# Plain and causal attention blocks with tree-gated feed-forward over eight sequences

A Trainium2 kernel in raw Bass, and a series of changes to it. Each change is traced through the code, then its result is given.

The kernel runs 16 phases, a plain and a causal attention pass for each of eight sequences. Each phase has 64 slots, and in every slot each engine issues its `core` work plus the finishing and preparing steps that the tables place there. The tensor engine computes scores `LEAD` slots ahead into `ps_max`; the vector engine reduces them to row maxima and transposes these into `shift_rows`, and DMAs copy them into `SHIFT_ROW` of `q_stack`, so that the second score product in `ps_key` comes out shifted. The scalar engine exponentiates it into `probs`, the tensor engine mixes values into `ps_out`, and projections and transposes pass through `ps_work`. Order comes from explicit semaphores: every engine keeps its own `Count`, and `take` makes the tensor engine wait for the last reader of a `ps_work` bank.

## The inputs

The reference program's inputs, by name, type and shape:

~~~text
L0_attn_a_x: float32 [8, 512, 256]
L0_attn_a_qkv_w: float32 [768, 256]
L0_attn_a_qkv_b: float32 [768]
L0_attn_a_out_w: float32 [256, 256]
L0_attn_a_out_b: float32 [256]
L0_attn_b_Wq: float32 [256, 256]
L0_attn_b_Wk: float32 [256, 256]
L0_attn_b_Wv: float32 [256, 256]
L0_attn_b_Wo: float32 [256, 256]
L0_ffn_Wq: float32 [256, 256]
L0_ffn_routers: float32 [255, 256]
L0_ffn_leaf_keys: float32 [256, 256]
L0_ffn_leaf_values: float32 [256, 256]
L0_ffn_Wout_w: float32 [256, 256]
L0_ffn_Wout_b: float32 [256]
~~~

## The kernel

This version passes the check below. Parts that the changes do not touch are left out, as marked.

~~~python
from contextlib import ExitStack
import numpy as np
import concourse.bass as bass
from concourse import mybir
F32 = mybir.dt.float32
BF16 = mybir.dt.bfloat16
ALU = mybir.AluOpType
ACT = mybir.ActivationFunctionType
AX_X = mybir.AxisListType.X
P = 128
BATCH, T, D = 8, 512, 256
HEADS = 16
DH = D // HEADS
PAIRS = DH // 2
TILES = T // P
KC = D // P
LEVELS = 8
LEAVES = 2 ** LEVELS
NODES = LEAVES - 1
EPS = 1e-5
THETA = 10000.0
SCALE = float(DH) ** -0.5
MASKED = -1e30
DMA = 16
GROUP = 4
GROUPS = HEADS // GROUP
COLS = 32
BLOCKS = P // COLS
VALUE = DH + 1
QUERY_PARTS = (0, 0, 0, 1, 1, 2)
KEY_PARTS = (0, 1, 2, 0, 1, 0)
SPLITS = len(QUERY_PARTS)
SPLIT_ROWS = SPLITS * DH
SHIFT_ROW = SPLIT_ROWS
STACK_ROWS = SPLIT_ROWS + 1
STEPS = GROUPS * TILES
SLOTS = STEPS * GROUP
GROUP_SLOTS = SLOTS // GROUPS
LEAD = 24
SHIFT_LAG = 2
MIX_LAG = 8
OUT_LAG = MIX_LAG + 1
TURN_LAG = MIX_LAG + 5
RING = 4
SCORE_BANKS = 3
PHASES = 2 * BATCH
AHEAD = 3
FINISH = (
    ("bias_input", 0, (), 1), ("bias_input", 1, (), 3),
    ("turn_attended", 0, (13,), 14), ("turn_attended", 1, (14,), 15),
    ("project_out", 0, (18, 19), 20), ("moments", 0, (), 21),
    ("project_out", 1, (21, 22), 23), ("moments", 1, (), 23), ("spread", 0, (), 24),
    ("normalize", 0, (), 27), ("normalize", 1, (), 28),
    ("turn_normed", 0, (30,), 31), ("turn_normed", 1, (31,), 32),
# ... lines 55 to 59 left out
PREPARE = (
# ... lines 61 to 66 left out
PREPARE_PLAIN = PREPARE + (
# ... lines 68 to 72 left out
PREPARE_CAUSAL = PREPARE + (
    ("products_k", 0, (), 4), ("products_k", 1, (), 4), ("products_k", 2, (), 7), ("products_k", 3, (), 7),
    ("rotate_k", 0, (), 10), ("rotate_k", 1, (), 11), ("high_k", 0, (), 11), ("high_k", 1, (), 12),
    ("products_q", 0, (), 12), ("products_q", 1, (), 12), ("products_q", 2, (), 14), ("products_q", 3, (), 14),
    ("rest_k", 0, (), 12), ("rest_k", 1, (), 13), ("middle_k", 0, (), 13), ("middle_k", 1, (), 14),
    ("low_k", 0, (), 16), ("low_k", 1, (), 16), ("rotate_q", 0, (), 18), ("rotate_q", 1, (), 19),
    ("high_q", 0, (), 19), ("high_q", 1, (), 20), ("rest_q", 0, (), 20), ("rest_q", 1, (), 21),
    ("middle_q", 0, (), 21), ("middle_q", 1, (), 22), ("low_q", 0, (), 22), ("low_q", 1, (), 23),
)
PREPARE_FIRST = (
    ("moments", 0), ("spread", 0), ("normalize", 0), ("moments", 1), ("spread", 1), ("normalize", 1),
    ("turn_normed", 0), ("turn_normed", 1), ("heads_k", 0), ("heads_k", 1), ("high_k", 0), ("heads_q", 0),
    ("high_k", 1), ("heads_q", 1), ("rest_k", 0), ("rest_k", 1), ("middle_k", 0), ("high_q", 0), ("middle_k", 1),
    ("high_q", 1), ("low_k", 0), ("low_k", 1), ("rest_q", 0), ("rest_q", 1), ("middle_q", 0), ("middle_q", 1),
    ("low_q", 0), ("low_q", 1), ("values", 0), ("values", 1),
)
FINISH_LAST = (
    ("turn_attended", 0), ("turn_attended", 1), ("project_out", 0), ("moments", 0), ("spread", 0),
    ("project_out", 1), ("normalize", 0), ("moments", 1), ("spread", 1), ("normalize", 1), ("turn_normed", 0),
# ... lines 92 to 96 left out
LEAF_LEVELS = ((0, 1, 2, 3), (4, 5), (6,), (7,), (7,))
BANK_STEPS = ("turn_attended", "project_out", "turn_normed", "gates", "turn_leaves", "mix", "heads_k", "heads_q",
              "values")
PLAIN_DMAS, CAUSAL_DMAS = 2 * SPLITS, 4 * SPLITS
EVENTS = (
# ... lines 102 to 108 left out
def causal(n):
    return n >= PHASES - AHEAD or (n >= AHEAD and n % 2 == AHEAD % 2)
def element(n):
    if n >= PHASES - AHEAD:
        return n - PHASES + BATCH
    return n if n < AHEAD else (n - AHEAD) // 2 + (0 if causal(n) else AHEAD)
def alone(n):
    return n < 0 or n >= PHASES
def tiles(i, n):
    return range(2 * i, 2 * i + 2) if alone(n) else range(TILES)
def ready_late(m):
    return m in (1, AHEAD, PHASES - 1)
def work_of(n):
    if n > 0:
        yield from ((slots, slot, step, i, n - 1) for step, i, slots, slot in FINISH)
    for m in range(max(n + 1, 1), min(n + 3, PHASES)):
        for step, i, slots, slot in PREPARE_CAUSAL if causal(m) else PREPARE_PLAIN:
            slots, slot = [(max(at, 0) if ready_late(m) else at) + SLOTS * (m - 1 - n) for at in slots], \
                (max(slot, 0) if ready_late(m) else slot) + SLOTS * (m - 1 - n)
            if 0 <= slot < SLOTS:
                yield slots, slot, step, i, m
def schedule(n):
    due = {}
    for _, slot, step, i, m in sorted(work_of(n), key=lambda w: w[1]):
        due.setdefault(slot, []).append((step, i, m))
    return due
def matmul_schedule(n):
    due = {}
    for slots, _, step, i, m in sorted(work_of(n), key=lambda w: w[1]):
        for part, slot in enumerate(slots):
            due.setdefault(slot, []).append((step, i, m, part))
    return due
def score_unit(n, slot):
    n, unit = n + (slot + LEAD) // SLOTS, (slot + LEAD) % SLOTS
    return n, unit, unit // 16, unit % 16 // TILES, unit % TILES
def score_bank(n, unit):
    return (unit + n % 2) % SCORE_BANKS
def units_since(n, unit):
    before = [(p, u) for p in (n - 1, n) for u in range(SLOTS) if (p, u) < (n, unit)]
    return next(i for i, (p, u) in enumerate(reversed(before)) if score_bank(p, u) == score_bank(n, unit))
def shift_due(n, unit):
    return unit % 16 == SHIFT_LAG and 16 < n * SLOTS + unit < PHASES * SLOTS + 16
def out_due(n, slot):
    if slot % GROUP_SLOTS == (GROUP_SLOTS - GROUP + TURN_LAG) % GROUP_SLOTS and (n > 0 or slot >= TURN_LAG):
        return (slot // GROUP_SLOTS - (1 if TURN_LAG >= GROUP else 0)) % GROUPS
    return None
def work_banks():
    uses = [(step, i, 0, -1) for step, i in PREPARE_FIRST if step in BANK_STEPS]
    for n in range(PHASES + 1):
        for slot in range(-LEAD if n == 0 else 0, SLOTS if n < PHASES else 0):
            if slot >= 0:
                if out_due(n, slot) is not None:
                    uses.append(("turn_out", n, slot))
                uses += [(step, i, m, n) for step, i, m, part in matmul_schedule(n).get(slot, ()) if part == 0]
    uses.append(("turn_out", PHASES, 0))
    uses += [(step, i, PHASES - 1, PHASES) for step, i in FINISH_LAST if step in BANK_STEPS]
    return {use: at % 2 for at, use in enumerate(uses)}
class Count:
    def __init__(self):
        self.n = dict.fromkeys(EVENTS, 0)
        self.last_read = {}
    def add(self, event, times=1):
        self.n[event] += times
    def some(self, event, back=0):
        return self.n[event] > back
    def of(self, event, back=0):
        return self.n[event] - back
    def next(self, event):
        self.add(event)
        return self.of(event)
def build(nc, x, w, out):
    with ExitStack() as ctx:
        def sb(name, shape, dt=F32):
            return ctx.enter_context(nc.sbuf_tensor(name, shape, dt))
        def bank(name, shape):
            return ctx.enter_context(nc.psum_tensor(name, shape, F32))
        def sem(name):
            return ctx.enter_context(nc.semaphore(name))
# ... lines 187 to 205 left out
        def values_of(s):
            return v_flat[s][:, 0:TILES * HEADS * VALUE].rearrange("p (t h d) -> p t h d", t=TILES, h=HEADS)
# ... lines 208 to 221 left out
        def tiles_of(i):
            return scratch[:, i, :].rearrange("p (t n) -> p t n", t=TILES)
        def halves_of(i):
            return scratch[:, i, :].rearrange("p (c n) -> p c n", c=2)
        def staged(i, n):
            room = (x_kept, x_causal)[i // 2][:, 2 * (i % 2):2 * (i % 2) + 2, :].rearrange("p t n -> p (t n)")
            return room[:, 0:KC * n].rearrange("p (k n) -> p k n", k=KC)
        normed_block, tanh_gates, leaf_probs = tiles_of(0), tiles_of(0), [tiles_of(1), tiles_of(2)]
        raw = dict(k=halves_of(0), q=halves_of(3))
        by_cos, by_sin = halves_of(1), halves_of(2)
        normed_heads = tiles_of(4)
        def rest_of(which, m):
            return halves_of(1) if which == "q" and not causal(m) else halves_of(4)
        ps_max = [bank(f"ps_max{i}", [P, T]) for i in range(SCORE_BANKS)]
        ps_key = [bank(f"ps_key{i}", [P, T]) for i in range(2)]
        ps_out = bank("ps_out", [P, T])
        ps_work = [bank(f"ps_work{i}", [P, T]) for i in range(2)]
        bank_of = {use: ps_work[i] for use, i in work_banks().items()}
        def by_tile(bank):
            return bank[:, :].rearrange("p (t n) -> p t n", t=2)
        def by_head(bank):
            return bank[:, :].rearrange("p (q j c) -> p q j c", q=TILES, j=GROUP)
        on = {name: sem(name) for name in EVENTS}
        first_loaded = sem("first_loaded")
        fold_loaded = sem("fold_loaded")
        rest_loaded = sem("rest_loaded")
# ... lines 248 to 254 left out
        FIRST = ("a_k", "a_q", "a_v", "a_k_bias", "a_q_bias", "a_v_bias")
        FOLD = ("ffn_q", "routers", "leaf_values", "ffn_o", "ffn_bias")
        REST = ("a_o", "b_q", "b_k", "b_v", "b_o", "a_o_bias", "cosine", "sine")
        block = ctx.enter_context(nc.Block())
        def load_weight(eng, name, loaded):
# ... lines 260 to 270 left out
            else:
                at = FOLD.index(name)
                dst, src = staged(at, w[name].shape[1]), by_rows(w[name])
            eng.dma_start(dst, src).then_inc(loaded, DMA)
        def program(core, steps, opening, closing):
            def phase(n):
                due = schedule(n)
                for slot in range(SLOTS):
                    core(n, slot)
                    for step, i, m in due.get(slot, ()):
                        if step in steps:
                            steps[step](m, i, n, bank_of.get((step, i, m, n)))
            for step, i in PREPARE_FIRST:
                if step in steps:
                    steps[step](0, i, -1, bank_of.get((step, i, 0, -1)))
            opening()
            for n in range(PHASES):
                phase(n)
            closing()
            for step, i in FINISH_LAST:
                if step in steps:
                    steps[step](PHASES - 1, i, PHASES, bank_of.get((step, i, PHASES - 1, PHASES)))
        def stream(m, n):
            if n >= m:
                return x_causal if causal(m) else x_plain
            return x_in if not causal(m) else x_moved if m < PHASES - 1 else x_plain
        def kept(m):
            return x_kept if m < PHASES - 2 else x_moved if m < PHASES - 1 else x_plain
        @block.sync
        def _(sp):
            count = Count()
            def one(tensor, e):
                return tensor[e].rearrange("(t p) d -> p t d", p=P)
            def load_x(m):
                if count.some("normed"):
                    sp.wait_ge(on["normed"], count.of("normed"))
                    sp.nop(nofuse=True)
                sp.dma_start(x_in[:, :, :], one(x, element(m))).then_inc(on["x_loaded"], DMA)
            def load_again(m):
                if count.some("x_ready"):
                    sp.wait_ge(on["x_ready"], count.of("x_ready"))
                    sp.nop(nofuse=True)
                sp.dma_start(x_again[:, :, :], one(x, element(m))).then_inc(on["x_again"], DMA)
            def send_shift(n, slot):
                n, unit, g, _, _ = score_unit(n, slot)
                if not shift_due(n, unit):
                    return
                n, g = (n, g - 1) if g else (n - 1, GROUPS - 1)
                sp.wait_ge(on["shift_row"], count.next("shift_row"))
                sp.nop(nofuse=True)
                sent = on["shift_sent0"] if g % 2 == 0 else on["shift_sent1"]
                row = q_stack[n % 2][SHIFT_ROW:STACK_ROWS, GROUP * g:GROUP * (g + 1), :]
                row = row.rearrange("o j (t b q) -> o (j t) b q", t=TILES, b=BLOCKS)
                for b in range(BLOCKS):
                    sp.dma_start(row[:, :, b, :], shift_rows[g % 2][COLS * b:COLS * b + GROUP * TILES, :])\
                      .then_inc(sent, DMA)
            def core(n, slot):
                send_shift(n, slot)
                if slot == 0:
                    if n > 0:
                        count.add("keyed_full", SLOTS)
                    else:
                        load_x(1)
                if slot == 10 and n + 2 < PHASES and not causal(n + 2):
                    load_x(n + 2)
                if slot == 40 and not causal(n):
                    load_again(n)
            def stack(m, which, part):
                dst = (q_stack if which == "q" else k_stack)[m % 2]
                held = on["stacked0"] if m % 2 == 0 else on["stacked1"]
                for r, holds in enumerate(QUERY_PARTS if which == "q" else KEY_PARTS):
                    if holds == part and causal(m):
                        for c in range(2):
                            rows = slice(r + SPLITS * PAIRS * c, r + SPLITS * PAIRS * (c + 1), SPLITS)
                            sp.dma_start(dst[rows, :, :], parts[which][part][:, c, :]).then_inc(held, DMA)
                    elif holds == part:
                        sp.dma_start(dst[r:SPLIT_ROWS:SPLITS, :, :], parts[which][part][:, :, :]).then_inc(held, DMA)
# ... lines 348 to 359 left out
            def stack_middle(which):
                def step(m, i, n, bank):
                    count.add("middle")
                    if i == 1:
                        sp.wait_ge(on["middle"], count.of("middle"))
                        sp.nop(nofuse=True)
                        stack(m, which, 1)
                return step
            def stack_low(which):
                def step(m, i, n, bank):
                    count.add("low")
                    if i == 1:
                        sp.wait_ge(on["low"], count.of("low"))
                        sp.nop(nofuse=True)
                        stack(m, which, 2)
                return step
            def normalize(m, i, n, bank):
                count.add("normed")
            def move():
                sp.wait_ge(on["x_ready"], count.of("x_ready"))
                sp.nop(nofuse=True)
                sp.wait_ge(on["normed"], count.of("normed"))
                sp.nop(nofuse=True)
                if count.some("kept"):
                    sp.wait_ge(on["kept"], count.of("kept") * DMA)
                    sp.nop(nofuse=True)
                sp.dma_start(x_moved[:, :, :], x_plain[:, :, :]).then_inc(on["moved"], DMA)
                count.add("moved")
            def keep():
                sp.wait_ge(on["x_ready"], count.of("x_ready"))
                sp.nop(nofuse=True)
                sp.wait_ge(on["moved"], count.of("moved") * DMA)
                sp.nop(nofuse=True)
                sp.dma_start(x_kept[:, :, :], x_moved[:, :, :]).then_inc(on["kept"], DMA)
                count.add("kept")
            def project_out(m, i, n, bank):
                count.add("x_ready")
                if i == 1 and causal(m) and n < PHASES - AHEAD:
                    keep()
                    move()
# ... lines 400 to 404 left out
                    move()
                if causal(m) and (i == 1 or alone(n)):
                    sp.wait_ge(on["x_ready"], count.of("x_ready"))
                    sp.nop(nofuse=True)
                    some = tiles(i, n)
                    sp.dma_start(one(out, element(m))[:, some[0]:some[-1] + 1, :],
                                 x_causal[:, some[0]:some[-1] + 1, :]).then_inc(on["stored"], DMA)
                    count.add("stored")
            def opening():
                for slot in range(-LEAD, 0):
                    send_shift(0, slot)
            def closing():
                pass
            sp.sem_inc(on["stored"], DMA)
            count.add("stored")
            load_x(0)
            for name in FIRST:
                load_weight(sp, name, first_loaded)
            for name in FOLD:
                load_weight(sp, name, fold_loaded)
# ... lines 425 to 433 left out
        def _(pool):
# ... lines 435 to 444 left out
            pool.affine_select(out=ident[:, :], in_=ident[:, :], compare_op=ALU.not_equal, fill=1.0, base=0,
                               pattern=[[-1, P]], channel_multiplier=1).then_inc(constants, 1)
            pool.affine_select(out=mask_b[:, T - P:], in_=mask_b[:, T - P:], compare_op=ALU.is_ge, fill=MASKED, base=0,
                               pattern=[[-1, P]], channel_multiplier=1).then_inc(constants, 1)
            ones = parts["k"][2][0:HEADS, 0, :]
            pool.memset(ones, 1.0).then_inc(ones_made, 1)
            pool.wait_ge(ones_made, 1)
            for s in range(2):
                pool.dma_start(k_stack[s][SHIFT_ROW:STACK_ROWS, :, :], ones).then_inc(ones_set, DMA)
            def core(n, slot):
                step, r = slot // 4, slot % 4
                if r == 3:
                    count.add("exp_done", GROUP)
                    if causal(n):
                        kb = step % TILES
                        tile = probs[step % RING][:, :, P * kb:P * kb + P]
                        pool.wait_ge(on["exp_done"], count.of("exp_done"))
                        pool.nop(nofuse=True)
                        pool.affine_select(out=tile, in_=tile, compare_op=ALU.is_ge, fill=0.0, base=0,
                                           pattern=[[0, GROUP], [1, P]], channel_multiplier=-1)\
                            .then_inc(on["causal_done"], 1)
            def add_bias(dst, i, bias):
                two = dst[:, 2 * i:2 * i + 2, :]
                row = wide_bias[bias][:, :].unsqueeze(1).broadcast_to([P, 2, D])
                pool.tensor_tensor(two, two, row, ALU.add).then_inc(on["biased"], 1)
            def bias_input(m, i, n, bank):
                if not causal(m):
                    if i == 0:
                        pool.wait_ge(on["x_again"], count.next("x_again") * DMA)
                        pool.nop(nofuse=True)
                    add_bias(x_again, i, "a_o_bias")
            def spread_step(m, i, n, bank):
                pool.wait_ge(on["variance"], count.next("variance"))
                pool.nop(nofuse=True)
                some = slice(tiles(i, n)[0], tiles(i, n)[-1] + 1)
                pool.tensor_tensor(rstd[:, some], variance[:, some], minus_half[:, some], ALU.pow)\
                    .then_inc(on["rstd"], 1)
            def normalize(m, i, n, bank):
                count.add("normed")
            def products(which):
                def step(m, i, n, bank):
# ... lines 486 to 488 left out
                    if i % 2 == 0:
                        pool.wait_ge(on["raw_ready"], count.next("raw_ready"))
                        pool.nop(nofuse=True)
                    if i == 0 and count.some("rotated"):
# ... lines 493 to 498 left out
            def heads(m, i, n, bank):
                if not causal(m):
                    count.add("raw_ready")
            def rotate(m, i, n, bank):
                if causal(m):
                    count.add("rotated")
            def low_part(which):
                def step(m, i, n, bank):
                    if m == 0 and which == "k" and i == 0:
                        pool.wait_ge(ones_set, 2 * DMA)
                    pool.wait_ge(on["middle"], count.next("middle"))
                    pool.nop(nofuse=True)
                    pool.tensor_tensor(parts[which][2][:, i, :], rest_of(which, m)[:, i, :], parts[which][1][:, i, :],
                                       ALU.subtract).then_inc(on["low"], 1)
                return step
            def opening():
                pool.wait_ge(rest_loaded, DMA * len(REST))
            def closing():
                pass
            program(core, dict(bias_input=bias_input, spread=spread_step, normalize=normalize,
                                            heads_k=heads, heads_q=heads,
                                            products_k=products("k"), products_q=products("q"),
                                            rotate_k=rotate, rotate_q=rotate, low_k=low_part("k"),
                                            low_q=low_part("q")), opening, closing)
        @block.scalar
        def _(act):
            count = Count()
            act.wait_ge(first_loaded, DMA * len(FIRST))
            def core(n, slot):
                step, j = slot // GROUP, slot % GROUP
                kb = step % TILES
                q0 = P * kb if causal(n) else 0
                if j == 0:
                    if count.some("mixed_done", RING - 1):
                        act.wait_ge(on["mixed_done"], count.of("mixed_done", RING - 1))
                    count.add("mixed_done")
                act.wait_ge(on["keyed_full"], count.next("keyed_full"))
                act.activation(probs[step % RING][:, j, q0:T], ps_key[slot % 2][:, 0:T - q0], ACT.Exp,
                               scale=SCALE).then_inc(on["exp_done"], 1)
                ended = (GROUP_SLOTS - GROUP + OUT_LAG) % GROUP_SLOTS
                if slot % GROUP_SLOTS == ended and (n > 0 or slot >= GROUP_SLOTS):
                    copy_out((slot // GROUP_SLOTS - 1) % GROUPS, OUT_LAG // GROUP)
            def copy_out(g, begun):
                act.wait_ge(on["mixed_done"], count.of("mixed_done", begun))
                act.activation(out_raw[g % 2][:, :], ps_out[:, :], ACT.Copy).then_inc(on["out_ready"], 1)
            def opening():
                pass
            def closing():
                copy_out(GROUPS - 1, 0)
            def turn(m, i, n, bank):
                act.wait_ge(on["turned_full"], count.next("turned_full"))
                dst = turned_heads if n < m else turned_block
                act.activation(dst[:, :, 2 * P * i:2 * P * i + 2 * P],
                               bank[:, :].rearrange("p (k n) -> p k n", k=KC), ACT.Copy).then_inc(on["turned"], 1)
            def gates(m, i, n, bank):
                act.wait_ge(on["gates_full"], count.next("gates_full"))
                act.activation(tanh_gates[:, 2 * i:2 * i + 2, 0:NODES], by_tile(bank)[:, :, 0:NODES], ACT.Tanh,
                               scale=0.5).then_inc(on["gates"], 1)
            def heads(which):
                def step(m, i, n, bank):
                    act.wait_ge(on["heads_full"], count.next("heads_full"))
                    dst = raw[which][:, i, :]
                    if causal(m):
                        act.activation(dst, bank[:, :], ACT.Copy).then_inc(on["raw_ready"], 1)
                    else:
                        act.activation(dst, bank[:, :], ACT.Identity,
                                       bias=head_bias[f"a_{which}_bias"][:, i:i + 1]).then_inc(on["raw_ready"], 1)
                    count.add("raw_ready")
                return step
            def high_part(which):
                def step(m, i, n, bank):
                    if causal(m):
                        act.wait_ge(on["rotated"], count.next("rotated"))
                    else:
                        act.wait_ge(on["raw_ready"], count.of("raw_ready"))
                    act.activation(parts[which][0][:, i, :], raw[which][:, i, :], ACT.Copy).then_inc(on["high"], 1)
                return step
            def middle_part(which):
                def step(m, i, n, bank):
                    act.wait_ge(on["rest"], count.next("rest"))
                    act.activation(parts[which][1][:, i, :], rest_of(which, m)[:, i, :], ACT.Copy)\
                       .then_inc(on["middle"], 1)
                return step
            def values(m, i, n, bank):
                count.add("values_full")
                if causal(m):
                    act.wait_ge(on["values_full"], count.of("values_full"))
                    act.activation(values_of(m % 2)[:, 2 * i:2 * i + 2, :, 0:DH],
                                   by_tile(bank).rearrange("p t (h d) -> p t h d", h=HEADS), ACT.Copy)\
                       .then_inc(on["values_ready"], 1)
# ... lines 589 to 593 left out
        def _(dve):
            count = Count()
            def largest(n, slot):
                n, unit, g, j, qt = score_unit(n, slot)
                if n < PHASES:
                    keys = P * (qt + 1) if causal(n) else T
                    dve.wait_ge(on["scores_full"], count.next("scores_full"))
                    src, dst = ps_max[score_bank(n, unit)][:, 0:keys], neg_max[g % 2][:, TILES * j + qt:TILES * j + qt + 1]
                    if causal(n):
# ... lines 603 to 609 left out
                if shift_due(n, unit):
                    h = (g + 1) % 2
                    sent = on["shift_sent0"] if h == 0 else on["shift_sent1"]
                    dve.wait_ge(on["max_done"], count.of("max_done", SHIFT_LAG + 1 if n < PHASES else 0))
                    if count.some(f"shift_sent{h}"):
                        dve.wait_ge(sent, count.of(f"shift_sent{h}") * DMA)
                    count.add(f"shift_sent{h}", BLOCKS)
                    dve.transpose(shift_rows[h][:, :], neg_max[h][:, :]).then_inc(on["shift_row"], 1)
            def divide(g, bank):
                turned = by_head(bank)
                if count.some("attended"):
                    dve.wait_ge(on["attended"], count.of("attended"))
                count.add("attended")
                dve.wait_ge(on["out_turned"], count.next("out_turned"))
                dve.reciprocal(inverse[:, :, :], turned[:, :, :, DH]).then_inc(on["inverse_done"], 1)
                dve.wait_ge(on["inverse_done"], count.next("inverse_done"))
                dst = attended[:, :, GROUP * DH * g:GROUP * DH * (g + 1)].rearrange("p q (j d) -> p q j d", j=GROUP)
                dve.tensor_tensor(dst, turned[:, :, :, 0:DH],
                                  inverse[:, :, :].unsqueeze(3).broadcast_to([P, TILES, GROUP, DH]), ALU.mult)\
                   .then_inc(on["attended"], 1)
            def core(n, slot):
                largest(n, slot)
                if out_due(n, slot) is not None:
                    divide(out_due(n, slot), bank_of["turn_out", n, slot])
            def opening():
                dve.wait_ge(constants, 6)
                dve.wait_ge(fold_loaded, DMA * len(FOLD))
                dve.wait_ge(fold_full, 1)
                for c in range(KC):
                    dve.tensor_copy(gate_w[:, c, 0:NODES], ps_max[c][:, 0:NODES]).then_inc(folded, 1)
                    dve.tensor_tensor(leaf_w[:, c, :], ps_key[c][:, 0:D], attended[:, 0, :], ALU.add)\
                       .then_inc(leaf_sum, 1)
                dve.wait_ge(leaf_sum, KC)
                dve.tensor_scalar(leaf_w[:, :, :], leaf_w[:, :, :], 2.0 ** -LEVELS, None, ALU.mult).then_inc(folded, 1)
                for slot in range(-LEAD, 0):
                    largest(0, slot)
            def closing():
                divide(GROUPS - 1, bank_of["turn_out", PHASES, 0])
            def add(m, i, bank, src):
                two = slice(2 * i, 2 * i + 2)
                dst = x_causal if causal(m) else x_plain
                dve.wait_ge(on["added_full"], count.next("added_full"))
                dve.tensor_tensor(dst[:, two, :], by_tile(bank), src[:, two, :], ALU.add).then_inc(on["x_ready"], 1)
                count.add("x_ready")
            def project_out(m, i, n, bank):
                if i == 0 and causal(m):
                    dve.wait_ge(on["kept"], count.of("kept") * DMA)
                    dve.wait_ge(on["stored"], count.next("stored") * DMA)
                elif not causal(m):
                    dve.wait_ge(on["biased"], count.next("biased"))
                    if i == 0 and count.some("moved"):
                        dve.wait_ge(on["moved"], count.of("moved") * DMA)
# ... lines 662 to 665 left out
            def mix(m, i, n, bank):
                add(m, i, bank, stream(m, n))
                if i == 1 and m < 2:
                    count.add("moved")
                    count.add("kept", m)
            def moments_step(m, i, n, bank):
                src = stream(m, n)
                if src is x_in and i == 0:
                    dve.wait_ge(on["x_loaded"], count.next("x_loaded") * DMA)
                elif src is x_moved and i == 0:
                    dve.wait_ge(on["moved"], count.of("moved") * DMA)
                elif n >= m or m == PHASES - 1:
                    dve.wait_ge(on["x_ready"], count.of("x_ready"))
                for t in (2 * i, 2 * i + 1):
                    last = dve.bn_stats(moments[:, t, :], src[:, t, :])
                last.then_inc(on["moments_done"], 1)
                count.add("moments_done")
            def spread_step(m, i, n, bank):
                dve.wait_ge(on["moments_done"], count.of("moments_done"))
                dve.nop(nofuse=True)
                some = tiles(i, n)
                for t in some:
                    last = dve.bn_aggr(spread[:, t, :], moments[:, t, :])
                last.then_inc(on["spread_done"], 1)
                dve.wait_ge(on["spread_done"], count.next("spread_done"))
                some = slice(some[0], some[-1] + 1)
                dve.tensor_scalar(variance[:, some], spread[:, some, 1], EPS, None, ALU.add)\
                   .then_inc(on["variance"], 1)
            def normalize(m, i, n, bank):
                src = stream(m, n)
                if i == 0 or alone(n):
                    dve.wait_ge(on["rstd"], count.next("rstd"))
                if i == 0:
                    if n < m and count.some("low"):
# ... lines 700 to 746 left out
            def rest_part(which):
                def step(m, i, n, bank):
                    dve.wait_ge(on["high"], count.next("high"))
                    if which == "q" and causal(m):
                        dve.wait_ge(on["low"], count.of("low"))
                    dve.tensor_tensor(rest_of(which, m)[:, i, :], raw[which][:, i, :], parts[which][0][:, i, :],
                                      ALU.subtract).then_inc(on["rest"], 1)
                    count.add("rest")
                return step
            def low_step(m, i, n, bank):
                count.add("low")
            def values(m, i, n, bank):
                dst = values_of(m % 2)[:, 2 * i:2 * i + 2, :, 0:DH]
                src = by_tile(bank).rearrange("p t (h d) -> p t h d", h=HEADS)
# ... lines 761 to 774 left out
        def _(pe):
            count = Count()
            def take(bank, event):
                if bank.name in count.last_read:
                    read, n = count.last_read[bank.name]
                    pe.wait_ge(on[read], count.of(read, count.n[read] - n))
                count.add(event)
                count.last_read[bank.name] = event, count.n[event]
            pe.wait_ge(constants, 6)
            pe.wait_ge(first_loaded, DMA * len(FIRST))
            def scores(n, unit, g, j, qt):
                if unit == 0:
                    held = on["stacked0"] if n % 2 == 0 else on["stacked1"]
# ... lines 788 to 796 left out
                pe.matmul(dst[:, 0:keys], q_stack[n % 2][0:SPLIT_ROWS, h, P * qt:P * qt + P],
                          k_stack[n % 2][0:SPLIT_ROWS, h, 0:keys], start=True, stop=True).then_inc(on["scores_full"], 1)
            def ahead(n, slot):
                n, unit, g, j, qt = score_unit(n, slot)
                if n < PHASES:
                    scores(n, unit, g, j, qt)
            def by_key(n, slot):
                step, j = slot // GROUP, slot % GROUP
                g, kb = step // TILES, step % TILES
                q0 = P * kb if causal(n) else 0
                if kb == 0 and j == 0:
                    sent = on["shift_sent0"] if g % 2 == 0 else on["shift_sent1"]
                    count.add(f"shift_sent{g % 2}", BLOCKS)
                    pe.wait_ge(sent, count.of(f"shift_sent{g % 2}") * DMA)
                if count.some("exp_done", 1):
                    pe.wait_ge(on["exp_done"], count.of("exp_done", 1))
                count.add("exp_done")
                h = GROUP * g + j
                pe.matmul(ps_key[slot % 2][:, 0:T - q0], k_stack[n % 2][0:STACK_ROWS, h, P * kb:P * kb + P],
                          q_stack[n % 2][0:STACK_ROWS, h, q0:T], start=True, stop=True).then_inc(on["keyed_full"], 1)
            def mixed(n, step, begun):
                g, kb = step // TILES, step % TILES
                q0 = P * kb if causal(n) else 0
                if causal(n):
                    pe.wait_ge(on["causal_done"], count.next("causal_done"))
                else:
                    pe.wait_ge(on["exp_done"], count.of("exp_done", begun))
# ... lines 824 to 834 left out
                last.then_inc(on["mixed_done"], 1)
            def turn_out(g, begun, bank):
                pe.wait_ge(on["out_ready"], count.of("out_ready", begun))
                take(bank, "attended")
                for qt in range(TILES):
                    last = pe.transpose(bank[:, P * qt:P * qt + P], out_raw[g % 2][:, P * qt:P * qt + P], ident[:, :])
                last.then_inc(on["out_turned"], 1)
            def core(n, slot):
                ahead(n, slot)
                if out_due(n, slot) is not None:
                    turn_out(out_due(n, slot), 1, bank_of["turn_out", n, slot])
                by_key(n, slot)
                if slot % GROUP == MIX_LAG % GROUP:
                    step = (slot - MIX_LAG) // GROUP
                    if step >= 0:
                        mixed(n, step, MIX_LAG - GROUP + 1)
                    elif n > 0:
                        mixed(n - 1, step + STEPS, MIX_LAG - GROUP + 1)
            def opening():
                pe.wait_ge(fold_loaded, DMA * len(FOLD))
                for c in range(KC):
                    for k in range(KC):
                        pe.matmul(ps_max[c][:, 0:NODES], staged(0, D)[:, k, P * c:P * c + P], staged(1, NODES)[:, k, :],
                                  start=(k == 0), stop=(k == KC - 1))
                for c in range(KC):
                    for k in range(KC):
                        last = pe.matmul(ps_key[c][:, 0:D], staged(2, D)[:, k, P * c:P * c + P], staged(3, D)[:, k, :],
                                         start=(k == 0), stop=(k == KC - 1))
                last.then_inc(fold_full, 1)
                pe.wait_ge(folded, KC + 1)
                pe.wait_ge(ones_set, 2 * DMA)
                for slot in range(-LEAD, 0):
                    ahead(0, slot)
            def closing():
                for late in range(MIX_LAG // GROUP):
                    step = STEPS - MIX_LAG // GROUP + late
                    mixed(PHASES - 1, step, SLOTS - GROUP * (step + 1))
                turn_out(GROUPS - 1, 0, bank_of["turn_out", PHASES, 0])
            def turn_tiles(src, i, bank):
                take(bank, "turned")
                for k in range(KC):
                    for t in range(2):
                        last = pe.transpose(by_tile(bank)[:, k, P * t:P * t + P], src[:, 2 * i + t, P * k:P * k + P],
                                            ident[:, :])
                last.then_inc(on["turned_full"], 1)
            def turn_attended(m, i, n, bank, parts):
                pe.wait_ge(on["attended"], count.of("attended"))
                turn_tiles(attended, i, bank)
            def turn_normed(m, i, n, bank, parts):
                pe.wait_ge(on["normed"], count.next("normed"))
                turn_tiles(normed_heads if n < m else normed_block, i, bank)
            def turn_leaves(m, i, n, bank, parts):
                if i == 0 or alone(n):
                    count.add("level_done", LEVELS + 1)
                    pe.wait_ge(on["level_done"], count.of("level_done"))
                turn_tiles(leaf_probs[(LEVELS - 1) % 2], i, bank)
            def rows(turned, weight, i, bank, width, read, parts, full):
                if 0 in parts:
                    pe.wait_ge(on["turned"], count.of("turned"))
                    take(bank, read)
                for t in parts:
# ... lines 896 to 901 left out
            def project_out(m, i, n, bank, parts):
                rows(turned_block, weights["b_o" if causal(m) else "a_o"], i, bank, D, "x_ready", parts, "added_full")
            def gates(m, i, n, bank, parts):
                rows(turned_block, gate_w, i, bank, NODES, "gates", parts, "gates_full")
            def mix(m, i, n, bank, parts):
                rows(turned_block, leaf_w, i, bank, D, "x_ready", parts, "added_full")
            def values(m, i, n, bank, parts):
                rows(turned_heads, weights["b_v" if causal(m) else "a_v"], i, bank, D, "values_ready", parts, "values_full")
            def heads(which):
                def step(m, i, n, bank, parts):
                    weight = weights[("b_" if causal(m) else "a_") + which]
                    if 0 in parts:
                        pe.wait_ge(on["turned"], count.of("turned"))
                        take(bank, "raw_ready")
                    for k in parts:
# ... lines 917 to 939 left out
def by_pairs(weight):
    inner = weight.shape[1:]
    return np.moveaxis(weight.reshape((HEADS, PAIRS, 2) + inner), (0, 1, 2), (2, 1, 0)).reshape((D,) + inner)
def by_dims(weight):
    inner = weight.shape[1:]
    return np.moveaxis(weight.reshape((HEADS // 2, 2, DH) + inner), (0, 1, 2), (2, 0, 1)).reshape((D,) + inner)
def rope_tables():
    rates = np.float32(THETA) ** (-(np.float32(2.0) * np.arange(PAIRS, dtype=np.float32)) / np.float32(DH))
    angles = np.repeat(rates.astype(np.float32), HEADS)[:, None] * np.arange(T, dtype=np.float32)[None, :]
    return np.cos(angles).astype(np.float32), np.sin(angles).astype(np.float32)
def kernel(**inputs):
# ... lines 951 to 966 left out
    w = {n[3:]: nc.dram_tensor(n, v.shape, F32, kind="ExternalInput").ap() for n, v in arrays.items()}
    out = nc.dram_tensor("out", (BATCH, T, D), F32, kind="ExternalOutput").ap()
# ... lines 969 to 971 left out
~~~

## The check

Each version is built for the chip and then run in the instruction-level simulator with its race detector on. The run must end, and the outputs must be finite and agree with the reference within bounds. A version can fail by a data race (a PSUM bank conflict among them), a semaphore race, a deadlock, NaN or inf, wrong values, a read of memory that it has not written, or a refusal by the build. The simulator fills memory that was never written with NaN and refuses most reads of bytes that still belong to an earlier tile.

## Change 1, to the kernel above

~~~diff
--- before.py
+++ after.py
@@ -42,7 +42,8 @@
 OUT_LAG = MIX_LAG + 1
 TURN_LAG = MIX_LAG + 5
 RING = 4
-SCORE_BANKS = 3
+SCORE_BANKS = 2
+WORK_BANKS = 3
 PHASES = 2 * BATCH
 AHEAD = 3
 FINISH = (
~~~

The change lowers `SCORE_BANKS` from 3 to 2, so that scores rotate over two `ps_max` banks, and defines `WORK_BANKS`, which nothing shown reads yet. Two things are to be checked: whether the `max_done` wait before each score matmul covers the bank's last reader where consecutive phases meet, and whether that tighter wait leaves the tensor and vector engines free of a circular wait.

`score_bank` is `(unit + n % 2) % SCORE_BANKS`. With two banks, unit 63 of an even phase lies in bank 1, and unit 0 of the odd phase after it in (0 + 1) % 2 = 1 again; leaving an odd phase, both lie in bank 0. `units_since` walks back through the same function, so it gives 0 at unit 0 of a phase, 2 at unit 1 and 1 at every other unit. A `max_done` wait set back by 0 asks for every earlier unit, 63 included. `largest` reads `ps_max[score_bank(n, unit)]`, so that unit is the bank's last reader.

Unit 0 of phase 1 is issued by `ahead` at slot 40 of phase 0. It waits for the `largest` of unit 63, which opens the vector engine's `core` at slot 39. That needs `scores_full` from slot 39 and work of slots up to 38, such as `divide` at slot 25 behind `turn_out` at slot 25. Scalar work up to slot 38 needs `keyed_full` only up to that slot. The tensor engine has issued all of it, so no wait points forward. `opening` indexes `ps_max[c]` for c = 0 and 1, and both exist.

Verdict: it passes the check.

Result: the version passed the check.

## Change 2, on top of change 1

~~~diff
--- before.py
+++ after.py
@@ -143,7 +143,7 @@
     n, unit = n + (slot + LEAD) // SLOTS, (slot + LEAD) % SLOTS
     return n, unit, unit // 16, unit % 16 // TILES, unit % TILES
 def score_bank(n, unit):
-    return (unit + n % 2) % SCORE_BANKS
+    return unit % SCORE_BANKS
 def units_since(n, unit):
     before = [(p, u) for p in (n - 1, n) for u in range(SLOTS) if (p, u) < (n, unit)]
     return next(i for i, (p, u) in enumerate(reversed(before)) if score_bank(p, u) == score_bank(n, unit))
@@ -236,7 +236,7 @@
         ps_max = [bank(f"ps_max{i}", [P, T]) for i in range(SCORE_BANKS)]
         ps_key = [bank(f"ps_key{i}", [P, T]) for i in range(2)]
         ps_out = bank("ps_out", [P, T])
-        ps_work = [bank(f"ps_work{i}", [P, T]) for i in range(2)]
+        ps_work = [bank(f"ps_work{i}", [P, T]) for i in range(WORK_BANKS)]
         bank_of = {use: ps_work[i] for use, i in work_banks().items()}
         def by_tile(bank):
             return bank[:, :].rearrange("p (t n) -> p t n", t=2)
~~~

The change makes `score_bank` depend on `unit` alone and allocates `WORK_BANKS` banks for `ps_work`, while `work_banks` still deals out two. Two things are to be checked: whether `units_since` and `largest` follow the new `ps_max` rotation across the boundary between phases, and whether `ps_max`, `ps_key`, `ps_out` and `ps_work` together fit the eight PSUM banks.

`score_bank` is now `unit % SCORE_BANKS`, which alternates 0 and 1. A phase has 64 units, so unit 63 lies in bank 1 and unit 0 of the next phase in bank 0. `units_since(n, 0)` passes over unit 63 of the phase before and stops at unit 62, giving 1, as for every other unit. In the version it starts from it gave 0 there. A `max_done` wait set back by 1 asks for the reduction of unit 62, the last reader of bank 0, while unit 63 occupies the other bank. `largest` picks its source with `ps_max[score_bank(n, unit)]`, so writer and reader follow one rotation.

Each bank is `[P, T]` in `F32`, 512 × 4 = 2048 bytes a partition. The Trainium skill's page on PSUM gives eight banks of 2 KiB. `ps_max` takes 2, `ps_key` 2, `ps_out` 1 and `ps_work` 3, which is exactly eight. `work_banks` ends in `at % 2`, so `bank_of` names only `ps_work[0]` and `ps_work[1]`. The third bank is neither written nor read, and each `take` keeps its reader.

Verdict: it passes the check.

Result: the version passed the check.

## Change 3, on top of change 2

~~~diff
--- before.py
+++ after.py
@@ -163,7 +163,7 @@
                 uses += [(step, i, m, n) for step, i, m, part in matmul_schedule(n).get(slot, ()) if part == 0]
     uses.append(("turn_out", PHASES, 0))
     uses += [(step, i, PHASES - 1, PHASES) for step, i in FINISH_LAST if step in BANK_STEPS]
-    return {use: at % 2 for at, use in enumerate(uses)}
+    return {use: at % WORK_BANKS for at, use in enumerate(uses)}
 class Count:
     def __init__(self):
         self.n = dict.fromkeys(EVENTS, 0)
~~~

The change makes `work_banks` deal its uses over `WORK_BANKS` banks, so all three `ps_work` banks serve in turn. Two things are to be checked: whether buffers such as `turned_block`, `raw` and `attended` stay ordered without the waits that two-bank reuse put in `take`, and whether each `take` waits for its bank's last reader when matmul parts of several steps interleave.

The scalar engine's `turn` rewrites `turned_block` after `turned_full`, whose increment sits on a transpose issued after the matmuls that read the old contents. The Trainium skill's page on TensorE says that matmuls complete in program order, so those reads are over. `divide` rewrites `attended` after `out_turned`: `turn_out` of group 0 stands at slot 25, behind `turn_attended` at slots 13 and 14. `raw` is written by `heads` and read by `high_part` on the scalar engine; the vector engine's `rest_part` waits for `high`, and its reads raise `rest`, which `middle_part` awaits on the scalar queue. None of these orders rests on `take`.

`take` stores event and count under `bank.name`, so the next taker waits for exactly that use's reader. Writer and reader both find their bank in `bank_of`. With `at % WORK_BANKS`, use k waits for the reader of use k-3. In the version it starts from, use k-1, earlier in the same stream, already waited for that reader, so all parts of use k-3 were issued by then. No wait is new, and no circle can form.

Verdict: it passes the check.

Result: the version passed the check.

## Change 4, to the kernel above

~~~diff
--- before.py
+++ after.py
@@ -36,7 +36,7 @@
 STEPS = GROUPS * TILES
 SLOTS = STEPS * GROUP
 GROUP_SLOTS = SLOTS // GROUPS
-LEAD = 24
+LEAD = 28
 SHIFT_LAG = 2
 MIX_LAG = 8
 OUT_LAG = MIX_LAG + 1
@@ -79,6 +79,13 @@
     ("high_q", 0, (), 19), ("high_q", 1, (), 20), ("rest_q", 0, (), 20), ("rest_q", 1, (), 21),
     ("middle_q", 0, (), 21), ("middle_q", 1, (), 22), ("low_q", 0, (), 22), ("low_q", 1, (), 23),
 )
+LATE = {
+    ("moments", 0): ((), 0), ("moments", 1): ((), 1), ("spread", 0): ((), 1), ("normalize", 0): ((), 3),
+    ("normalize", 1): ((), 4), ("turn_normed", 0): ((6,), 7), ("turn_normed", 1): ((7,), 8),
+    ("heads_k", 0): ((9, 10), 10), ("heads_k", 1): ((11, 12), 12), ("heads_q", 0): ((15, 16), 16),
+    ("heads_q", 1): ((20, 20), 20), ("values", 0): ((26, 27), 28), ("values", 1): ((43, 45), 46),
+}
+LATE_BY = 9
 PREPARE_FIRST = (
     ("moments", 0), ("spread", 0), ("normalize", 0), ("moments", 1), ("spread", 1), ("normalize", 1),
     ("turn_normed", 0), ("turn_normed", 1), ("heads_k", 0), ("heads_k", 1), ("high_k", 0), ("heads_q", 0),
@@ -118,15 +125,21 @@
     return range(2 * i, 2 * i + 2) if alone(n) else range(TILES)
 def ready_late(m):
     return m in (1, AHEAD, PHASES - 1)
+def prepare_work(m):
+    for step, i, slots, slot in PREPARE_CAUSAL if causal(m) else PREPARE_PLAIN:
+        if not ready_late(m):
+            yield slots, slot, step, i
+        elif (step, i) in LATE:
+            yield *LATE[step, i], step, i
+        else:
+            yield slots, slot + LATE_BY, step, i
 def work_of(n):
     if n > 0:
         yield from ((slots, slot, step, i, n - 1) for step, i, slots, slot in FINISH)
     for m in range(max(n + 1, 1), min(n + 3, PHASES)):
-        for step, i, slots, slot in PREPARE_CAUSAL if causal(m) else PREPARE_PLAIN:
-            slots, slot = [(max(at, 0) if ready_late(m) else at) + SLOTS * (m - 1 - n) for at in slots], \
-                (max(slot, 0) if ready_late(m) else slot) + SLOTS * (m - 1 - n)
-            if 0 <= slot < SLOTS:
-                yield slots, slot, step, i, m
+        for slots, slot, step, i in prepare_work(m):
+            if 0 <= slot + SLOTS * (m - 1 - n) < SLOTS:
+                yield tuple(at % SLOTS for at in slots), slot % SLOTS, step, i, m
 def schedule(n):
     due = {}
     for _, slot, step, i, m in sorted(work_of(n), key=lambda w: w[1]):
@@ -293,7 +306,7 @@
         def stream(m, n):
             if n >= m:
                 return x_causal if causal(m) else x_plain
-            return x_in if not causal(m) else x_moved if m < PHASES - 1 else x_plain
+            return x_in if not causal(m) else x_plain if ready_late(m) else x_moved
         def kept(m):
             return x_kept if m < PHASES - 2 else x_moved if m < PHASES - 1 else x_plain
         @block.sync
@@ -411,8 +424,7 @@
                                  x_causal[:, some[0]:some[-1] + 1, :]).then_inc(on["stored"], DMA)
                     count.add("stored")
             def opening():
-                for slot in range(-LEAD, 0):
-                    send_shift(0, slot)
+                pass
             def closing():
                 pass
             sp.sem_inc(on["stored"], DMA)
@@ -451,7 +463,21 @@
             pool.wait_ge(ones_made, 1)
             for s in range(2):
                 pool.dma_start(k_stack[s][SHIFT_ROW:STACK_ROWS, :, :], ones).then_inc(ones_set, DMA)
+            def send_shift(n, slot):
+                n, unit, g, _, _ = score_unit(n, slot)
+                if not shift_due(n, unit):
+                    return
+                n, g = (n, g - 1) if g else (n - 1, GROUPS - 1)
+                pool.wait_ge(on["shift_row"], count.next("shift_row"))
+                pool.nop(nofuse=True)
+                sent = on["shift_sent0"] if g % 2 == 0 else on["shift_sent1"]
+                row = q_stack[n % 2][SHIFT_ROW:STACK_ROWS, GROUP * g:GROUP * (g + 1), :]
+                row = row.rearrange("o j (t b q) -> o (j t) b q", t=TILES, b=BLOCKS)
+                for b in range(BLOCKS):
+                    pool.dma_start(row[:, :, b, :], shift_rows[g % 2][COLS * b:COLS * b + GROUP * TILES, :])\
+                      .then_inc(sent, DMA)
             def core(n, slot):
+                send_shift(n, slot)
                 step, r = slot // 4, slot % 4
                 if r == 3:
                     count.add("exp_done", GROUP)
@@ -513,6 +539,8 @@
                 return step
             def opening():
                 pool.wait_ge(rest_loaded, DMA * len(REST))
+                for slot in range(-LEAD, 0):
+                    send_shift(0, slot)
             def closing():
                 pass
             program(core, dict(bias_input=bias_input, spread=spread_step, normalize=normalize,
@@ -674,7 +702,7 @@
                     dve.wait_ge(on["x_loaded"], count.next("x_loaded") * DMA)
                 elif src is x_moved and i == 0:
                     dve.wait_ge(on["moved"], count.of("moved") * DMA)
-                elif n >= m or m == PHASES - 1:
+                elif n >= m or src is x_plain:
                     dve.wait_ge(on["x_ready"], count.of("x_ready"))
                 for t in (2 * i, 2 * i + 1):
                     last = dve.bn_stats(moments[:, t, :], src[:, t, :])
~~~

The change raises `LEAD` to 28, reschedules the `ready_late` phases by `LATE` and `LATE_BY`, reads `x_plain` for phase `AHEAD`, and adds `send_shift` to Pool's `core` and `opening`, leaving the sync engine's `core` call. Two things are to be checked: whether each shift row is sent once per count of `shift_sent0` and `shift_sent1`, and whether each sender's `shift_row` count matches the transpose it sends.

With `LEAD` 28, units 18, 34 and 50 fall at slots -10, 6 and 22. Pool sends unit 18's group from `opening` and the others from `core`; sync sends from `core` alone. Group 0 is sent once, every later group twice, so `shift_sent1` gains 128 for group 1 where the waits count 64. The first wait on it is `by_key` at slot 16.

Pool's counts are 1 at unit 18 and 2 at unit 34, matching the transposes. Sync's first due call is slot 6, where `count.next("shift_row")` returns 1 although unit 34 (g = 2) names `shift_rows[1]`, filled by the second transpose. Before it, sync's `core` waits only in `load_x(1)`, for phase 0's `normed`.

The score of unit 34 is issued by `ahead` at slot 6, behind `by_key` at slot 0. That waits for 64 on `shift_sent0`, Pool's four DMAs of group 0, which themselves start at `shift_row` ≥ 1. Sync's DMA starts on that same value, so it reads `shift_rows[1]` while nothing has been written there, well ahead of slot 16.

Verdict: it reads memory that it has not written, or goes out of bounds.

Result: the version read memory that it had not written, or went out of bounds.

~~~text
RuntimeError: Attempt to read data for sbuf tensor shift_rows1 (id: 56) accessed memory that's uninitialized
~~~

## Change 5, to the kernel above

~~~diff
--- before.py
+++ after.py
@@ -79,6 +79,13 @@
     ("high_q", 0, (), 19), ("high_q", 1, (), 20), ("rest_q", 0, (), 20), ("rest_q", 1, (), 21),
     ("middle_q", 0, (), 21), ("middle_q", 1, (), 22), ("low_q", 0, (), 22), ("low_q", 1, (), 23),
 )
+LATE = {
+    ("moments", 0): ((), 0), ("moments", 1): ((), 1), ("spread", 0): ((), 1), ("normalize", 0): ((), 3),
+    ("normalize", 1): ((), 4), ("turn_normed", 0): ((6,), 7), ("turn_normed", 1): ((7,), 8),
+    ("heads_k", 0): ((9, 10), 10), ("heads_k", 1): ((11, 12), 12), ("heads_q", 0): ((15, 16), 16),
+    ("heads_q", 1): ((20, 20), 20), ("values", 0): ((26, 27), 28), ("values", 1): ((43, 45), 46),
+}
+LATE_BY = 9
 PREPARE_FIRST = (
     ("moments", 0), ("spread", 0), ("normalize", 0), ("moments", 1), ("spread", 1), ("normalize", 1),
     ("turn_normed", 0), ("turn_normed", 1), ("heads_k", 0), ("heads_k", 1), ("high_k", 0), ("heads_q", 0),
@@ -118,15 +125,21 @@
     return range(2 * i, 2 * i + 2) if alone(n) else range(TILES)
 def ready_late(m):
     return m in (1, AHEAD, PHASES - 1)
+def prepare_work(m):
+    for step, i, slots, slot in PREPARE_CAUSAL if causal(m) else PREPARE_PLAIN:
+        if not ready_late(m):
+            yield slots, slot, step, i
+        elif (step, i) in LATE:
+            yield *LATE[step, i], step, i
+        else:
+            yield slots, slot + LATE_BY, step, i
 def work_of(n):
     if n > 0:
         yield from ((slots, slot, step, i, n - 1) for step, i, slots, slot in FINISH)
     for m in range(max(n + 1, 1), min(n + 3, PHASES)):
-        for step, i, slots, slot in PREPARE_CAUSAL if causal(m) else PREPARE_PLAIN:
-            slots, slot = [(max(at, 0) if ready_late(m) else at) + SLOTS * (m - 1 - n) for at in slots], \
-                (max(slot, 0) if ready_late(m) else slot) + SLOTS * (m - 1 - n)
-            if 0 <= slot < SLOTS:
-                yield slots, slot, step, i, m
+        for slots, slot, step, i in prepare_work(m):
+            if 0 <= slot + SLOTS * (m - 1 - n) < SLOTS:
+                yield tuple(at % SLOTS for at in slots), slot % SLOTS, step, i, m
 def schedule(n):
     due = {}
     for _, slot, step, i, m in sorted(work_of(n), key=lambda w: w[1]):
@@ -293,7 +306,7 @@
         def stream(m, n):
             if n >= m:
                 return x_causal if causal(m) else x_plain
-            return x_in if not causal(m) else x_moved if m < PHASES - 1 else x_plain
+            return x_in if not causal(m) else x_plain if ready_late(m) else x_moved
         def kept(m):
             return x_kept if m < PHASES - 2 else x_moved if m < PHASES - 1 else x_plain
         @block.sync
~~~

The change reschedules the preparation of the `ready_late` phases by `LATE` and `LATE_BY`, and makes `stream` return `x_plain` instead of `x_moved` for phase `AHEAD`. Two things are to be checked: whether the `x_plain` read in `moments_step` for that phase is ordered after the `mix` write that signals `x_ready`, and whether no other use takes the `ps_work` bank of `values` between its parts.

`work_of` runs phase 0's finishing steps in phase 1 and phase 3's `LATE` steps in phase 2, `moments` at slots 0 and 1. Phase 0's `mix` calls `add`, which writes `x_plain` on the vector engine, tiles 2 and 3 for i = 1, and raises `x_ready`. `stream(3, 2)` now returns `x_plain`. In `moments_step`, `src is x_in` and `src is x_moved` are false, and `n >= m or m == PHASES - 1` asks 2 >= 3 or 3 == 15. No branch waits, so `bn_stats` reads tiles 2 and 3 unordered behind that write: a data race. `largest` in between waits for `scores_full`, which orders at most vector work older than the add.

The Trainium skill's page on VectorE says its drain does not make a same-engine read after write safe. It also says that one intervening op removes the measured staleness, and `bn_stats` of tiles 0 and 1 intervenes; the check's ordering rule is what breaks.

For `values`, another use of its bank must pass `take`, which waits for `values_ready`; `turn_out` falls at slots 41 and 57, outside parts 43 and 45.

Verdict: it fails with a data race.

Result: the version failed with a data race.

~~~text
RaceCondition: Single-core race (core 0)
READ(x_plain) without proper synchronization with prior op WRITE(x_plain) which is DVE instruction #271, but this READ is only synchronized with DVE instructions through #269.
Prior Instruction I-5727 : DVE TensorTensor wait:S[added_full]>=4 out=[dt.float32@x_plain_set+512:[[1024, 128], [1, 512]]] in=[dt.float32@ps_work0_set:[[512, 128], [1, 512]], dt.float32@x_plain_set+512:[[1024, 128], [1, 512]]] op=AluOpType.add  update:S[x_ready]++1
Current Instruction I-5734 : DVE BNStats out=[dt.float32@moments_set+12:[[24, 128], [1, 6]]] in=[dt.float32@x_plain_set+512:[[1024, 128], [1, 256]]] 
~~~
